# A change to a kernel

A Trainium2 kernel in raw Bass. Each change is traced through the code before it is run; then its result is given, and at the end why.

## The inputs

The reference program's inputs, by name, type and shape:

~~~text
x: float32 [1, 256, 256]
ctx_1024: float32 [1, 4096, 256]
mask_BxS2_bf1: bool [1, 4096]
L0_xattn_ln_x_g: float32 [256]
L0_xattn_ln_x_b: float32 [256]
L0_xattn_ln_l_g: float32 [256]
L0_xattn_ln_l_b: float32 [256]
L0_xattn_qn_g: float32 [64]
L0_xattn_kn_g: float32 [64]
L0_xattn_Wq: float32 [256, 1024]
L0_xattn_Wkv: float32 [256, 2048]
L0_xattn_Wout: float32 [1024, 256]
L0_xattn_bout: float32 [256]
L0_attn_Wq: float32 [256, 256]
L0_attn_bq: float32 [256]
L0_attn_Wk: float32 [256, 256]
L0_attn_bk: float32 [256]
L0_attn_Wv: float32 [256, 256]
L0_attn_bv: float32 [256]
L0_attn_Wo: float32 [256, 256]
L0_attn_bo: float32 [256]
L0_attn_Wfc: float32 [256, 256]
L0_attn_bfc: float32 [256]
L0_attn_proj: float32 [44, 16]
L0_ffn_Wg: float32 [256, 8]
L0_ffn_W1: float32 [8, 256, 1024]
L0_ffn_b1: float32 [8, 1024]
L0_ffn_W2: float32 [8, 1024, 256]
L0_ffn_b2: float32 [8, 256]
L0_ffn_Ws1: float32 [256, 1024]
L0_ffn_bs1: float32 [1024]
L0_ffn_Ws2: float32 [1024, 256]
L0_ffn_bs2: float32 [256]
~~~

## The kernel

This version passes the check below. Parts that the changes do not touch are left out, as marked.

~~~python
from contextlib import ExitStack
import concourse.bass as bass
from concourse import mybir
ALU = mybir.AluOpType
ACT = mybir.ActivationFunctionType
AX_X = mybir.AxisListType.X
F32 = mybir.dt.float32
F32R = mybir.dt.float32r
U32 = mybir.dt.uint32
P = 128
D = 256
KD = D // P
NQ = 256
QT = NQ // P
# ... lines 15 to 17 left out
H = 16
# ... lines 19 to 28 left out
DHP = 16
# ... lines 30 to 32 left out
VW = DHP + 1
# ... lines 34 to 94 left out
def perceiver_kernel(nc, a, out):
    with ExitStack() as outer:
        def sem(name):
            return outer.enter_context(nc.semaphore(name))
# ... lines 99 to 101 left out
        ident = keep("ident", [P, P])
# ... lines 103 to 106 left out
        attention(nc, sem, a, x_res, ident, ones, neg_half, fw, ew)
        with ExitStack() as scope:
            ew.rest(lambda name, shape, dt=F32: scope.enter_context(nc.sbuf_tensor(name, shape, dt)))
            performer(nc, sem, a, x_res, ident, ones, neg_half, fw, ew)
            experts(nc, sem, a, x_res, out, ident, neg_half, ew)
# ... lines 112 to 114 left out
        last = nc.tensor.matmul(out, stationary(k, s), moving(k, m), start=n == 0, stop=n == len(terms) - 1)
# ... lines 116 to 119 left out
def attention(nc, sem, a, x_res, ident, ones, neg_half, fw, ew):
    FIRST = 2 * NU + 2
    with ExitStack() as ctx:
# ... lines 123 to 140 left out
        q_parts = ring(2, "q_parts", [P, 2, 2, NQ], F32R)
# ... lines 142 to 149 left out
        probs = ring(4, "probs", [P, 2, 2, NQ])
        probs_sum = ring(2, "probs_sum", [P, 2, 2, NQ])
        heads_out, inverse = [affine[b][:].rearrange("p k i n -> p k (i n)") for b in range(2)]
# ... lines 153 to 156 left out
        s_ps = [[ctx.enter_context(nc.psum_tensor(f"s_ps{h}{c}", [P, 2, NQ], F32)) for c in range(2)] for h in range(2)]
        o_ps = [ctx.enter_context(nc.psum_tensor(f"o_ps{b}", [P, 2, NQ], F32)) for b in range(2)]
# ... lines 159 to 177 left out
        kept_done, totals_done, inverse_done, out_kept, y_done, y_added = (
            sem("kept_done"), sem("totals_done"), sem("inverse_done"), sem("out_kept"), sem("y_done"), sem("y_added"))
# ... lines 180 to 259 left out
        def _(sp):
# ... lines 261 to 303 left out
            for h in range(H // KD):
                sp.dma_start(fw.proj_bd[DHP * h:DHP * (h + 1), h, :], a["L0_attn_proj"]).then_inc(fw.proj_in, 16)
# ... lines 306 to 315 left out
        def _(pe):
# ... lines 317 to 331 left out
            def transpose_z(u):
# ... lines 333 to 338 left out
                for k in range(KD):
                    for i in range(2):
                        last = nc.tensor.transpose(zt_ps(u, k)[:, i * P:(i + 1) * P], z[u % 2][:, i, k * P:(k + 1) * P], ident[:])
# ... lines 342 to 353 left out
            def transpose_q(t):
                pe.wait_ge(qn_done, t + 1)
                for i in range(2):
                    for j in range(QT):
                        last = nc.tensor.transpose(q_ps(t, i)[:, j * P:(j + 1) * P], qn[:, j, i, :], ident[:])
                last.then_inc(qt_done, 1)
            def transpose_k(n):
# ... lines 361 to 368 left out
                for j in range(2):
                    last = nc.tensor.transpose(kt_ps(n)[:, j * P:(j + 1) * P], kn_at(n)[:, j].rearrange("p c d -> p (c d)"), ident[:])
# ... lines 371 to 438 left out
            keep_busy(nc, s_ps[1][1][:, 0, 0:P], ident[:], ident[:], 14)
            transpose_z(0)
            keep_busy(nc, s_ps[1][1][:, 0, 0:P], ident[:], ident[:], 12)
# ... lines 442 to 507 left out
            keep_busy(nc, o_ps[0][:, 0, :], ident[:], fw.w["Wq"][:, 0, :], 4)
        @block.scalar
        def _(act):
# ... lines 511 to 525 left out
            def gain(u):
# ... lines 527 to 539 left out
                nc.scalar.activation(xn[:, 2 * u:2 * u + 2, :, 0, :].rearrange("p i k n -> p k i n"), affine[u % 2][:], ACT.Copy).then_inc(xn_hi, 1)
            def queries_hi(t):
# ... lines 542 to 544 left out
                nc.scalar.activation(wq[:, :, 0, :], wq_raw[:], ACT.Copy).then_inc(wq_hi, 1)
# ... lines 546 to 549 left out
            def keep_qt(t):
                act.wait_ge(qt_done, t + 1)
                nc.scalar.activation(q_parts[t % 2][:, :, 0, :], o_ps[t % 2][:], ACT.Copy, scale=gqk_col[:]).then_inc(qt_hi, 1)
# ... lines 553 to 558 left out
            def keep_raw(n):
                if kn_prior[n] is not None:
                    act.wait_ge(kt_done, kn_prior[n] + 1)
                nc.scalar.activation(kn_at(n).rearrange("p j c d -> p (j c d)"), kv_ps[n % 2][:, 0, :], ACT.Copy).then_inc(raw_done, 1)
            def keep_v(n):
# ... lines 564 to 567 left out
                nc.scalar.activation(v_at(n).rearrange("p j c d -> p (j c d)"), kv_ps[n % 2][:, 1, :],
                                     ACT.Copy, scale=tile_mask[:, t:t + 1]).then_inc(v_kept, 1)
            def keep_kt(n):
# ... lines 571 to 577 left out
                nc.scalar.activation(kt_at(n)[:, 0, :], kt_ps(n), ACT.Copy).then_inc(kt_hi, 1)
# ... lines 579 to 585 left out
            def keep_sums(g):
# ... lines 587 to 589 left out
                if g < NPASS - 1:
                    nc.scalar.activation(heads_out, o_ps[g % 2][:], ACT.Copy).then_inc(kept_done, 1)
                else:
                    for j in range(2):
                        nc.scalar.activation(heads_out[:, j, :], o_ps[g % 2][:, j, :], ACT.Copy).then_inc(kept_done, 1)
            def weights_hi(g):
                act.wait_ge(w_in, 32 * (g + 1))
                nc.scalar.activation(w_quad[g % 2][:, :, 0, :], w_raw[:], ACT.Copy).then_inc(w_hi, 1)
# ... lines 598 to 693 left out
        def _(dve):
# ... lines 695 to 719 left out
            def offset(u):
# ... lines 721 to 724 left out
                nc.vector.scalar_tensor_tensor(mean_off[b][:], mean_var[b][:, 0, 0:1], -1.0, rstd[b][:, 0:1], ALU.mult, ALU.mult).then_inc(off_done, 1)
            def center(u):
# ... lines 727 to 729 left out
                nc.vector.tensor_scalar(z[b][:, 1, :], source(u)[:, 1, :], mean_var[b][:, 1, 0:1], rstd[b][:, 1:2],
                                        ALU.subtract, ALU.mult).then_inc(z_second, 1)
# ... lines 732 to 745 left out
            def scale_q(t):
                dve.wait_ge(q_rms_done, t + 1)
                nc.vector.scalar_tensor_tensor(qn[:].rearrange("p j i (c d) -> p (j i c) d", d=DH),
                                               q_rms[:].unsqueeze(2).to_broadcast([P, 2 * 4, DH]), 1.0 / RMS_FLOOR,
                                               o_ps[t % 2][:].rearrange("p j (h d) -> p (j h) d", d=DH), ALU.min, ALU.mult).then_inc(qn_done, 1)
            def qt_rest(t):
                dve.wait_ge(qt_hi, t + 1)
                nc.vector.scalar_tensor_tensor(q_parts[t % 2][:, :, 1, :], o_ps[t % 2][:], gqk_col[:], q_parts[t % 2][:, :, 0, :].bitcast(F32),
                                               ALU.mult, ALU.subtract).then_inc(qt_lo, 1)
            def scale_k(n):
# ... lines 756 to 764 left out
                nc.vector.scalar_tensor_tensor(kn_at(n), k_rms[n % 2][:].unsqueeze(3).to_broadcast([P, 2, 2, DH]), 1.0 / RMS_FLOOR,
                                               k_rows, ALU.min, ALU.mult).then_inc(kn_done, 1)
            def add_weights(n, c):
# ... lines 768 to 772 left out
                if t == 0:
                    if g >= 2:
                        dve.wait_ge(totals_done, g - 1)
                    nc.vector.tensor_scalar(total, probs_at(n)[:, :, c, :], seen, None, ALU.mult).then_inc(sum_done, 1)
                else:
                    nc.vector.scalar_tensor_tensor(total, probs_at(n)[:, :, c, :], seen, total, ALU.mult, ALU.add).then_inc(sum_done, 1)
# ... lines 779 to 786 left out
            def normalise(g, part):
# ... lines 788 to 791 left out
                nc.vector.reciprocal(inverse[:, j, half], totals_ps(g)[:, j, half]).then_inc(inverse_done, 1)
                dve.wait_ge(inverse_done, 4 * g + part + 1)
                nc.vector.tensor_tensor(heads_out[:, j, half], heads_out[:, j, half], inverse[:, j, half], ALU.mult).then_inc(out_kept, 1)
# ... lines 795 to 799 left out
            def add_heads():
                added = NPASS - 1
                dve.wait_ge(y_added, added)
                for j in range(2):
                    dve.wait_ge(totals_done, NPASS + j)
                    nc.vector.reciprocal(inverse_q[:, j], totals_q(j)).then_inc(inverse_done, 1)
                    dve.wait_ge(inverse_done, 4 * (NPASS - 1) + j + 1)
                    dve.wait_ge(y_done, NPASS + j)
                    for c in range(2):
                        for i in range(QT):
                            if j or c:
                                dve.wait_ge(y_added, added - 1)
                            nc.vector.scalar_tensor_tensor(x_res[:, i, :], head_ps(j, c, i), inverse_q[:, j, i, c:c + 1], x_res[:, i, :],
                                                           ALU.mult, ALU.add).then_inc(y_added, 1)
# ... lines 814 to 830 left out
            nc.vector.scalar_tensor_tensor(gqk_col[:], gq_col[:, 0:1], DH ** -0.5, gq_col[:, 1:2], ALU.mult, ALU.mult).then_inc(col_done, 1)
            link(nc.vector.scalar_tensor_tensor(gqk[:], gq[:, 0, :], DH ** -0.5, gq[:, 1, :], ALU.mult, ALU.mult))
# ... lines 833 to 839 left out
            link(nc.vector.scalar_tensor_tensor(bound[:, 0:DH], gqk[:], -1.0, gqk[:], ALU.mult, ALU.max))
# ... lines 841 to 845 left out
            link(nc.vector.tensor_scalar(bound[:, DH + 1:DH + 2], bound[:, DH:DH + 1], float(DH), -EXP_ROOM, ALU.mult, ALU.add))
            nc.vector.tensor_scalar(minus_bound[:], bound[:, DH + 1:DH + 2], 0.0, -1.0, ALU.max, ALU.mult).then_inc(bound_done, 1)
# ... lines 848 to 907 left out
            for e in range(FIRST, STEPS - 4, 4):
# ... lines 909 to 931 left out
                if e == FIRST:
                    dve.wait_ge(bout_in, 16)
                    nc.vector.tensor_tensor(x_res[:], x_res[:], bout[:].unsqueeze(1).to_broadcast([P, QT, D]), ALU.add).then_inc(bout_added, 1)
# ... lines 935 to 959 left out
        def _(pool):
# ... lines 961 to 966 left out
            def root_of(u):
                pool.wait_ge(aggr_done, u + 1)
                if u == 0:
                    nc.gpsimd.tensor_scalar(var_eps[u % 2][:], mean_var[u % 2][:, :, 1], 1.0 + LN_EPS, LN_EPS ** 2, ALU.mult, ALU.add).then_inc(eps_done, 1)
# ... lines 971 to 980 left out
            nc.gpsimd.memset(neg_half[:], -0.5).then_inc(const_done, 1)
            nc.gpsimd.memset(ident[:], 0.0).then_inc(ident_zeroed, 1)
            pool.wait_ge(ident_zeroed, 1)
            nc.gpsimd.affine_select(out=ident[:], in_=ident[:], compare_op=ALU.not_equal, fill=1.0,
                                    base=0, pattern=[[-1, P]], channel_multiplier=1).then_inc(ident_done, 1)
            pool.wait_ge(const_done, 1)
            root_of(0)
            root_of(1)
            nc.gpsimd.memset(ones[:], 1.0).then_inc(const_done, 1)
            root_q(0)
            root_of(2)
            root(0)
            root(1)
            root(2)
            root_of(3)
            root(3)
            root_of(4)
            nc.gpsimd.memset(fw.proj_bd[:], 0.0).then_inc(fw.blocks_zeroed, 1)
            nc.gpsimd.memset(fw.diag_bd[:], 0.5 * DHP ** -0.5).then_inc(fw.blocks_started, 1)
            nc.gpsimd.memset(fw.pair_mask[:], 1.0).then_inc(fw.blocks_started, 1)
            for m in range(FIRST // 2):
                e = 2 * m
                if m:
                    root(e + 2)
                    root(e + 3)
                if m and m + 2 in unit_of:
                    root_of(unit_of[m + 2])
                if m == query_pair(1, 0):
                    root_q(1)
                if m == 10:
                    pool.wait_ge(fw.blocks_started, 2)
                    for k, (tile, pattern, rows_of) in enumerate(((fw.diag_bd, [[-DHP, H // KD]], DHP), (fw.pair_mask, [[-M, 2], [0, VW]], M))):
                        nc.gpsimd.affine_select(out=tile[:], in_=tile[:], compare_op=ALU.is_ge, fill=0.0, base=0,
                                                pattern=pattern, channel_multiplier=1).then_inc(fw.blocks_half, 1)
                        pool.wait_ge(fw.blocks_half, 1 + k)
                        nc.gpsimd.affine_select(out=tile[:], in_=tile[:], compare_op=ALU.is_ge, fill=0.0, base=rows_of - 1,
                                                pattern=[[-s, c] for s, c in pattern], channel_multiplier=-1).then_inc(fw.blocks_done, 1)
            root(FIRST + 2)
            root(FIRST + 3)
            for e in range(FIRST, STEPS - 4, 4):
                root(e + 4)
                root(e + 5)
                if e in query_at:
                    root_q(query_at[e])
                root(e + 6)
                root(e + 7)
def row_norm(nc, dve, own, eps_done, root_done, src, dst, stats, mean_var, var_eps, rstd):
    for j in range(QT):
        last = nc.vector.bn_stats(stats[:, j, :], src[:, j, :])
    last.then_inc(own, 1)
    dve.wait_ge(own, 1)
    for j in range(QT):
        last = nc.vector.bn_aggr(mean_var[:, j, :], stats[:, j, :])
    last.then_inc(own, 1)
    dve.wait_ge(own, 2)
    nc.vector.tensor_scalar_add(var_eps[:], mean_var[:, :, 1], LN_EPS).then_inc(eps_done, 1)
    dve.wait_ge(root_done, 1)
    for j in range(QT):
        last = nc.vector.tensor_scalar(dst[:, j, :], src[:, j, :], mean_var[:, j, 0:1], rstd[:, j:j + 1],
                                       ALU.subtract, ALU.mult)
    return last
def performer(nc, sem, a, x_res, ident, ones, neg_half, fw, ew):
    HH = H // KD
    EW = HH * M
    QUERY, KEY = 0, 1
    with ExitStack() as ctx:
        def sb(name, shape, dt=F32):
            return ctx.enter_context(nc.sbuf_tensor("f_" + name, shape, dt))
        w, columns, spread = fw.w, fw.columns, fw.spread
        stats, mean_var, var_eps, rstd = sb("stats", [P, QT, 6]), sb("mean_var", [P, QT, 2]), sb("var_eps", [P, QT]), sb("rstd", [P, QT])
        z, zt = sb("z", [P, QT, D]), sb("zt", [P, KD, NQ])
        proj_bd, diag_bd, pair_mask = fw.proj_bd, fw.diag_bd, fw.pair_mask
        qk_t = sb("qk_t", [P, 2, KD, 2, NQ], F32R)
        proj_p = sb("proj_p", [P, 2, EW], F32R)
        qk_sq = sb("qk_sq", [P, 2, KD, NQ])
        v_one = sb("v_one", [P, QT, H, VW])
        feat_eps = sb("feat_eps", [P, PAIR])
        top = sb("top", [P, 2, QT * KD, HH])
        top_key = sb("top_key", [P, 2, H])
        less = sb("less", [P, 2, QT * KD, HH])
# ... lines 1061 to 1067 stand in the diff
            sem("f_own"), sem("f_eps_done"), sem("f_root_done"), sem("f_z_done"), sem("f_zt_done"), sem("f_zt_kept"))
        k_done, q_done, v_done = sem("f_k_done"), sem("f_q_done"), sem("f_v_done")
        k_kept, q_kept, k_lo, q_lo, v_kept = sem("f_k_kept"), sem("f_q_kept"), sem("f_k_lo"), sem("f_q_lo"), sem("f_v_kept")
        proj_scaled, proj_hi, proj_split, ones_set = sem("f_proj_scaled"), sem("f_proj_hi"), sem("f_proj_split"), sem("f_ones_set")
        k_exponents, q_exponents = sem("f_k_exponents"), sem("f_q_exponents")
        key_tops, key_top, key_top_all = sem("f_key_tops"), sem("f_key_top"), sem("f_key_top_all")
        k_less, q_less, k_shifted, q_shifted = sem("f_k_less"), sem("f_q_less"), sem("f_k_shifted"), sem("f_q_shifted")
        k_feats, q_feats = sem("f_k_feats"), sem("f_q_feats")
# ... lines 1076 to 1081 stand in the diff
            return ps[:, (6 if n == QUERY else 4) + half, 0:NQ]
        def v_ps(j):
            return ps[:, 2 * j:2 * j + 2, 360:360 + P]
        def bank(n, j, half):
            return (4 if n == QUERY else 0) + 2 * j + half
        def exponents(n, j):
            b = bank(n, j, 0)
            return ps[:, b:b + 2, 0:EW].rearrange("p b (h m) -> p b h m", m=M)
        def fc_ps(j):
            return ps[:, 7 if j else 0, 0:D]
# ... lines 1092 to 1097 stand in the diff
        def _(sp):
            sp.dma_start(ew.w1_raw[1][:], a["ffn_W1"][1].rearrange("(k p) f -> p k f", p=P)).then_inc(ew.w1_in[1], 16)
            sp.dma_start(ew.w2_raw[1][:], a["ffn_W2"][1].rearrange("(t p) n -> p t n", p=P)).then_inc(ew.w2_in[1], 16)
        @block.gpsimd
        def _(pool):
            pool.wait_ge(eps_done, 1)
            nc.gpsimd.tensor_tensor(rstd[:], var_eps[:], neg_half[:, 0:QT], ALU.pow).then_inc(root_done, 1)
            pool.wait_ge(ew.w1_hi, 1)
            pool.wait_ge(zt_kept, 1)
            pool.wait_ge(proj_split, 1)
            nc.gpsimd.tensor_tensor(ew.w1_first[:, :, 1, :], ew.w1_raw[0][:], ew.w1_first[:, :, 0, :].bitcast(F32),
                                    ALU.subtract).then_inc(ew.w1_lo, 1)
            pool.wait_ge(key_top, 1)
            nc.gpsimd.partition_all_reduce(top_key[:, 1, :], top_key[:, 0, :], P, bass.bass_isa.ReduceOp.max).then_inc(key_top_all, 1)
            nc.gpsimd.iota(ew.number[:], [[1, E]], base=0, channel_multiplier=0).then_inc(ew.numbered, 1)
        @block.tensor
        def _(pe):
            def busy(bank, count):
                keep_busy(nc, ps[:, bank, 0:D], ident[:], w["Wq"][:, 0, :], count)
            def transposed(n, name, done):
                for half in range(KD):
                    for k in range(KD):
                        last = nc.tensor.matmul(qt_ps(n, half), w[name][:, k, half * P:(half + 1) * P],
                                                zt[:, k, :], start=k == 0, stop=k == KD - 1)
                    last.then_inc(done, 1)
            def exponents_of(n, parts_done, done):
                for j in range(QT):
                    for half in range(KD):
                        if j == 0:
                            pe.wait_ge(parts_done, half + 1)
                        b = ps[:, bank(n, j, half)]
                        part_products(nc, b[:, 0:EW], lambda k, s: qk_t[:, n, half, s, j * P:(j + 1) * P],
                                      lambda k, s: proj_p[:, s, :], 1)
                        last = nc.tensor.matmul(b[:, EW:EW + HH], qk_sq[:, n, half, j * P:(j + 1) * P],
                                                diag_bd[:], start=True, stop=True)
                    last.then_inc(done, 1)
            pe.wait_ge(fw.w_in, 16 * len(w))
            busy(7, 6)
            pe.wait_ge(z_done, 1)
            for k in range(KD):
                for j in range(QT):
                    last = nc.tensor.transpose(ps[:, k, j * P:(j + 1) * P], z[:, j, k * P:(k + 1) * P], ident[:])
            last.then_inc(zt_done, 1)
            busy(7, 2)
            pe.wait_ge(zt_kept, 1)
            transposed(KEY, "Wk", k_done)
            transposed(QUERY, "Wq", q_done)
            pe.wait_ge(proj_split, 1)
            pe.wait_ge(fw.blocks_done, 2)
            exponents_of(KEY, k_lo, k_exponents)
            pe.wait_ge(q_lo, KD)
            exponents_of(QUERY, q_lo, q_exponents)
            pe.wait_ge(key_top, 1)
            for j in range(QT):
                for half in range(KD):
                    for k in range(KD):
                        last = nc.tensor.matmul(v_ps(j)[:, half, :], zt[:, k, j * P:(j + 1) * P], w["Wv"][:, k, half * P:(half + 1) * P],
                                                start=k == 0, stop=k == KD - 1)
            last.then_inc(v_done, 1)
            pe.wait_ge(q_shifted, 1)
            busy(5, 2)
            for j in range(QT):
                pe.wait_ge(q_shifted, 2)
                pe.wait_ge(q_feats, j + 1)
                for g in range(NPAIR):
                    at = g * NQ + j * P
                    last = nc.tensor.transpose(ps[0:PAIR, 4 + at // 512, at % 512:at % 512 + P],
                                               feats[:, QUERY, j, g * PAIR:(g + 1) * PAIR], ident[:])
            last.then_inc(qp_done, 1)
            pe.wait_ge(k_shifted, 1)
            pe.wait_ge(v_kept, 1)
            for j in range(QT):
                nc.tensor.matmul(ps[0:PAIR, 0, 0:NPAIR * 2 * VW], feat_eps[:], v_one[:, j].rearrange("p h d -> p (h d)"),
                                 start=j == 0, stop=False, skip_group_check=True)
            for j in range(QT):
                pe.wait_ge(k_feats, j + 1)
                for g in range(NPAIR):
                    last = nc.tensor.matmul(ps[0:PAIR, 0, g * 2 * VW:(g + 1) * 2 * VW], feats[:, KEY, j, g * PAIR:(g + 1) * PAIR],
                                            v_one[:, j, 2 * g:2 * g + 2, :].rearrange("p h d -> p (h d)"),
                                            start=False, stop=j == QT - 1, skip_group_check=True)
            last.then_inc(context_done, 1)
            busy(1, 1)
            pe.wait_ge(qp_kept, 1)
            pe.wait_ge(context_kept, 1)
            for half in range(KD):
                for g in range(4 * half, 4 * half + 4):
                    last = nc.tensor.matmul(ps[head_rows(g), 1 + half, 0:NQ], k_ctx[:, g].rearrange("f c d -> f (c d)"),
                                            qp_t[:, g * NQ:(g + 1) * NQ], start=True, stop=True, skip_group_check=True,
                                            tile_position=(0, 32 * (g % 4)))
                last.then_inc(sums_done, 1)
            pe.wait_ge(context_kept, 2)
            for half in range(KD):
                for g in range(4 * half, 4 * half + 4):
                    last = nc.tensor.matmul(ps[head_rows(g), 3 + half, 0:NQ], kv_ctx[:, g].rearrange("f c d -> f (c d)"),
# ... lines 1192 to 1199 stand in the diff
                    last = nc.tensor.matmul(ps[:, 5 + half, 0:NQ], w["Wo"][:, k, half * P:(half + 1) * P], o_t[:, k, :],
# ... lines 1201 to 1208 stand in the diff
                    last = nc.tensor.matmul(fc_ps(j), h_t[:, k, j * P:(j + 1) * P], w["Wfc"][:, k, :],
                                            start=False, stop=k == KD - 1)
                    if k == KD - 1:
                        last.then_inc(fc_done, 1)
            busy(3, 1)
        @block.scalar
        def _(act):
            act.wait_ge(ew.w1_in[0], 16)
            nc.scalar.activation(ew.w1_first[:, :, 0, :], ew.w1_raw[0][:], ACT.Copy).then_inc(ew.w1_hi, 1)
            act.wait_ge(ew.w2_in[0], 16)
            nc.scalar.activation(ew.w2_first[:, :, 0, :], ew.w2_raw[0][:], ACT.Copy).then_inc(ew.w2_hi, 1)
            act.wait_ge(fw.bias_in, 16 * 5)
            def parts(n, name, done, kept):
                for half in range(KD):
                    act.wait_ge(done, half + 1)
                    nc.scalar.activation(qk_t[:, n, half, 0, :], qt_ps(n, half), ACT.Identity, bias=columns[name][:, half:half + 1])
                    nc.scalar.activation(qk_sq[:, n, half, :], qt_ps(n, half), ACT.Square,
                                         bias=columns[name][:, half:half + 1]).then_inc(kept, 1)
            def exponentials(n, shifted, done):
                for j in range(QT):
                    act.wait_ge(shifted, j + 1)
                    nc.scalar.activation(feats[:, n, j], feats[:, n, j], ACT.Exp).then_inc(done, 1)
            parts(KEY, "bk", k_done, k_kept)
            parts(QUERY, "bq", q_done, q_kept)
            exponentials(QUERY, q_shifted, q_feats)
            exponentials(KEY, k_shifted, k_feats)
# ... lines 1235 to 1240 stand in the diff
        @block.vector
        def _(dve):
            flat = proj_bd[:].rearrange("p h m -> p (h m)")
            for j in range(QT):
                last = nc.vector.bn_stats(stats[:, j, :], x_res[:, j, :])
            last.then_inc(own, 1)
            dve.wait_ge(own, 1)
            for j in range(QT):
                last = nc.vector.bn_aggr(mean_var[:, j, :], stats[:, j, :])
            last.then_inc(own, 1)
            dve.wait_ge(own, 2)
            nc.vector.tensor_scalar_add(var_eps[:], mean_var[:, :, 1], LN_EPS).then_inc(eps_done, 1)
            dve.wait_ge(fw.proj_in, 16 * HH)
            nc.vector.tensor_scalar_mul(flat, flat, DHP ** -0.25).then_inc(proj_scaled, 1)
            nc.vector.memset(feat_eps[:], FEAT_EPS).then_inc(ones_set, 1)
            dve.wait_ge(root_done, 1)
            for j in range(QT):
                last = nc.vector.tensor_scalar(z[:, j, :], x_res[:, j, :], mean_var[:, j, 0:1], rstd[:, j:j + 1], ALU.subtract, ALU.mult)
            last.then_inc(z_done, 1)
            dve.wait_ge(proj_scaled, 1)
            nc.vector.tensor_copy(proj_p[:, 0, :], flat).then_inc(proj_hi, 1)
            dve.wait_ge(zt_done, 1)
            nc.vector.tensor_copy(zt[:], ps[:, 0:KD, 0:NQ]).then_inc(zt_kept, 1)
            dve.wait_ge(proj_hi, 1)
            nc.vector.tensor_tensor(proj_p[:, 1, :], flat, proj_p[:, 0, :].bitcast(F32), ALU.subtract).then_inc(proj_split, 1)
            nc.vector.memset(v_one[:], 1.0).then_inc(ones_set, 1)
            dve.wait_ge(fw.bias_in, 16 * 5)
            def lo_parts(n, name, kept, done):
                for half in range(KD):
                    dve.wait_ge(kept, half + 1)
                    nc.vector.scalar_tensor_tensor(qk_t[:, n, half, 1, :], qt_ps(n, half), columns[name][:, half:half + 1],
                                                   qk_t[:, n, half, 0, :].bitcast(F32), ALU.add, ALU.subtract).then_inc(done, 1)
            def shift(n, j, done):
                nc.vector.tensor_tensor(feats[:, n, j].rearrange("p (k h m) -> p k h m", k=KD, m=M), exponents(n, j),
                                        less[:, n, 2 * j:2 * j + 2].unsqueeze(3).to_broadcast([P, KD, HH, M]), ALU.subtract).then_inc(done, 1)
            lo_parts(KEY, "bk", k_kept, k_lo)
            lo_parts(QUERY, "bq", q_kept, q_lo)
            for j in range(QT):
                dve.wait_ge(k_exponents, j + 1)
                nc.vector.reduce_max(top[:, KEY, 2 * j:2 * j + 2], exponents(KEY, j), AX_X).then_inc(key_tops, 1)
            dve.wait_ge(key_tops, 2)
            nc.vector.tensor_tensor(top_key[:, 0, :], top[:, KEY, 0:KD].rearrange("p k h -> p (k h)"),
                                    top[:, KEY, KD:2 * KD].rearrange("p k h -> p (k h)"), ALU.max).then_inc(key_top, 1)
            for j in range(QT):
                dve.wait_ge(q_exponents, j + 1)
                last = nc.vector.reduce_max(top[:, QUERY, 2 * j:2 * j + 2], exponents(QUERY, j), AX_X)
            last.then_inc(own, 1)
            dve.wait_ge(own, 3)
            nc.vector.tensor_tensor(less[:, QUERY], diagonal(QUERY), top[:, QUERY], ALU.add).then_inc(q_less, 1)
            dve.wait_ge(q_less, 1)
            for j in range(QT):
                shift(QUERY, j, q_shifted)
            dve.wait_ge(v_done, 1)
            dve.wait_ge(ones_set, 2)
            for j in range(QT):
                last = nc.vector.tensor_tensor(v_one[:, j, :, 0:DHP].rearrange("p (k h) d -> p k h d", k=KD),
                                               v_ps(j).rearrange("p k (h d) -> p k h d", d=DHP),
                                               spread["bv"][:].rearrange("p (k h d) -> p k h d", k=KD, d=DHP), ALU.add)
            last.then_inc(v_kept, 1)
            dve.wait_ge(key_top_all, 1)
            nc.vector.tensor_tensor(less[:, KEY].rearrange("p (j k) h -> p j (k h)", j=QT).rearrange("p j (k h) -> p j k h", k=KD),
                                    diagonal(KEY).rearrange("p (j k) h -> p j k h", j=QT),
                                    top_key[:, 1, :].rearrange("p (k h) -> p k h", k=KD).unsqueeze(1).to_broadcast([P, QT, KD, HH]),
                                    ALU.add).then_inc(k_less, 1)
            dve.wait_ge(k_less, 1)
            for j in range(QT):
                shift(KEY, j, k_shifted)
            dve.wait_ge(qp_done, 1)
            nc.vector.tensor_scalar_add(qp_t[:], ps[0:PAIR, 4:8].rearrange("p b n -> p (b n)"), FEAT_EPS).then_inc(qp_kept, 1)
            dve.wait_ge(fw.blocks_done, 2)
            dve.wait_ge(context_done, 1)
            sums = ps[0:PAIR, 0, 0:NPAIR * 2 * VW].rearrange("p (g c d) -> p g c d", g=NPAIR, d=VW)
            mask = pair_mask[:, :, 0:DHP].unsqueeze(1).to_broadcast([PAIR, NPAIR, 2, DHP])
# ... lines 1314 to 1324 stand in the diff
                                    ALU.subtract).then_inc(ew.w1_lo, 1)
            for j in range(QT):
                dve.wait_ge(fc_done, j + 1)
                last = nc.vector.scalar_tensor_tensor(x_res[:, j, :], fc_ps(j), 0.0, x_res[:, j, :], ALU.max, ALU.add)
            last.then_inc(own, 1)
            dve.wait_ge(own, 4)
def experts(nc, sem, a, x_res, out, ident, neg_half, ew):
    E1 = E + 1
    BANKS = FT * NQ // 512
    FB = FT // BANKS
    FH = FT // 2
    with ExitStack() as ctx:
        def sb(name, shape, dt=F32):
            return ctx.enter_context(nc.sbuf_tensor("e_" + name, shape, dt))
        def pair(name, shape, dt=F32):
            return [sb(f"{name}{b}", shape, dt) for b in range(2)]
        w1_raw, w2_raw = ew.w1_raw, ew.w2_raw
        b1 = pair("b1_now", [P, FT])
        w1 = [ew.w1_first, ew.w1_second]
        w2 = [ew.w2_first, sb("w2_second", [P, FT, 2, D], F32R)]
        b2 = sb("b2", [E1, D])
        wg = sb("wg", [P, KD, E])
        stats, mean_var, var_eps, rstd = sb("stats", [P, QT, 6]), sb("mean_var", [P, QT, 2]), sb("var_eps", [P, QT]), sb("rstd", [P, QT])
        z, zt = sb("z", [P, QT, D]), sb("zt", [P, KD, NQ])
        zp = sb("zp", [P, KD, 2, NQ], F32R)
        logit_top, neg_top = sb("logit_top", [P, QT, 8]), sb("neg_top", [P, QT])
        gate_exp, gate_sum, gate_inv = sb("gate_exp", [P, QT, E]), sb("gate_sum", [P, QT]), sb("gate_inv", [P, QT])
        gate = sb("gate", [P, QT, E])
        best, best_at = sb("best", [P, QT, 8]), sb("best_at", [P, QT, 8], U32)
        best_f, two = sb("best_f", [P, QT, 2]), sb("two", [P, QT, 4])
        number_f = sb("number_f", [P, E])
        picked = sb("picked", [P, QT, 2, E])
        share = sb("share", [P, QT, E1])
        share_t = sb("share_t", [E1, NQ])
        act_f = sb("act_f", [P, FT, NQ])
        act_p = sb("act_p", [P, 2, FT, NQ], F32R)
        h_ps = ctx.enter_context(nc.psum_tensor("e_h_ps", [P, FT, NQ], F32))
        y_ps = [ctx.enter_context(nc.psum_tensor(f"e_y_ps{b}", [P, QT, D], F32)) for b in range(2)]
        gate_ps = ctx.enter_context(nc.psum_tensor("e_gate_ps", [P, 512], F32))
        bias_ps = ctx.enter_context(nc.psum_tensor("e_bias_ps", [P, QT, D], F32))
        w1_in, w2_in, w1_hi, w1_lo, w2_hi, w2_lo = ew.w1_in, ew.w2_in, ew.w1_hi, ew.w1_lo, ew.w2_hi, ew.w2_lo
        b1_kept, b2_in, wg_in = sem("e_b1_kept"), sem("e_b2_in"), sem("e_wg_in")
        own, eps_done, root_done, z_done, zt_done, zt_kept = (
            sem("e_own"), sem("e_eps_done"), sem("e_root_done"), sem("e_z_done"), sem("e_zt_done"), sem("e_zt_kept"))
        zp_hi, zp_done, logits_done, neg_done, gate_exp_done = (
            sem("e_zp_hi"), sem("e_zp_done"), sem("e_logits_done"), sem("e_neg_done"), sem("e_gate_exp_done"))
        share_done, share_t_done, share_t_kept, bias_done = (
            sem("e_share_done"), sem("e_share_t_done"), sem("e_share_t_kept"), sem("e_bias_done"))
        up_done, silu_done, act_hi, act_lo, down_done, added = (
            sem("e_up_done"), sem("e_silu_done"), sem("e_act_hi"), sem("e_act_lo"), sem("e_down_done"), sem("e_added"))
        first_rows, row_added, stored = sem("e_first_rows"), sem("e_row_added"), sem("e_stored")
        block = ctx.enter_context(nc.Block())
        def last_ps(j):
            return y_ps[(E1 - 1) % 2][:, 0, :] if j == 0 else bias_ps[:, 1, :]
        @block.sync
        def _(sp):
            sp.dma_start(wg[:], a["L0_ffn_Wg"].rearrange("(k p) e -> p k e", p=P)).then_inc(wg_in, 16)
            sp.dma_start(b2[:], a["ffn_b2"]).then_inc(b2_in, 16)
            def load(t):
                e = bass.ds(t.n, 1)
                sp.wait_ge(w1_lo, t.n - 1)
                sp.dma_start(w1_raw[t.slot][:], a["ffn_W1"][e].rearrange("e (k p) f -> p (e k) f", p=P)).then_inc(w1_in[t.slot], 16)
                sp.wait_ge(w2_lo, t.n - 1)
                sp.dma_start(w2_raw[t.slot][:], a["ffn_W2"][e].rearrange("e (t p) n -> p (e t) n", p=P)).then_inc(w2_in[t.slot], 16)
            run(sp, load, 2, E1, 2)
            rows_out = out.rearrange("o (j p) d -> j p (o d)", p=P)
            for j in range(QT):
                sp.wait_ge(row_added, j + 1)
                sp.dma_start(rows_out[j], x_res[:, j, :]).then_inc(stored, 16)
            sp.wait_ge(stored, 16 * QT)
        @block.gpsimd
        def _(pool):
            pool.wait_ge(eps_done, 1)
            nc.gpsimd.tensor_tensor(rstd[:], var_eps[:], neg_half[:, 0:QT], ALU.pow).then_inc(root_done, 1)
            def lo1(t):
                pool.wait_ge(w1_hi, t.n + 1)
                nc.gpsimd.tensor_tensor(w1[t.slot][:, :, 1, :], w1_raw[t.slot][:], w1[t.slot][:, :, 0, :].bitcast(F32),
                                        ALU.subtract).then_inc(w1_lo, 1)
                biases(t)
            def biases(t):
# ... lines 1405 to 1411 left out
        def _(pe):
            keep_busy(nc, h_ps[:, 0, :], ident[:], x_res[:, 0, :], 7)
            pe.wait_ge(z_done, 1)
            for k in range(KD):
                for j in range(QT):
                    last = nc.tensor.transpose(y_ps[k][:, 0, j * P:(j + 1) * P], z[:, j, k * P:(k + 1) * P], ident[:])
                last.then_inc(zt_done, 1)
            keep_busy(nc, h_ps[:, 0, :], ident[:], x_res[:, 0, :], 2)
# ... lines 1420 to 1470 left out
            for j in range(QT):
                last = nc.tensor.transpose(bias_ps[0:E1, j, 0:P], share[:, j, :], ident[:])
# ... lines 1473 to 1482 left out
        def _(act):
            def hi1(t):
# ... lines 1485 to 1487 left out
                nc.scalar.activation(w1[t.slot][:, :, 0, :], w1_raw[t.slot][:], ACT.Copy).then_inc(w1_hi, 1)
            def hi2(t):
# ... lines 1490 to 1492 left out
                nc.scalar.activation(w2[t.slot][:, :, 0, :], w2_raw[t.slot][:], ACT.Copy).then_inc(w2_hi, 1)
# ... lines 1494 to 1507 left out
            nc.scalar.activation(zp[:, 1, 0, :], y_ps[1][:, 0, :], ACT.Copy).then_inc(zp_hi, 1)
            act.wait_ge(zt_kept, 1)
            nc.scalar.activation(zp[:, 0, 0, :], y_ps[0][:, 0, :], ACT.Copy).then_inc(zp_hi, 1)
# ... lines 1511 to 1520 left out
        def _(dve):
# ... lines 1522 to 1539 left out
            def add(t):
# ... lines 1541 to 1543 left out
                for j in range(QT):
                    last = nc.vector.scalar_tensor_tensor(x_res[:, j, :], y_ps[t.slot][:, j, :], share[:, j, bass.ds(t.n, 1)],
                                                          x_res[:, j, :], ALU.mult, ALU.add)
# ... lines 1547 to 1566 left out
            link(nc.vector.reciprocal(gate_inv[:], gate_sum[:]))
            for j in range(QT):
                link(nc.vector.tensor_scalar(gate[:, j, :], gate_exp[:, j, :], gate_inv[:, j:j + 1], None, ALU.mult))
# ... lines 1570 to 1574 left out
            link(nc.vector.reciprocal(two[:, :, 1], two[:, :, 0]))
            link(nc.vector.memset(share[:], SHARED))
            for j in range(QT):
                link(nc.vector.tensor_scalar(two[:, j, 2:4], best[:, j, 0:2], two[:, j, 1:2], None, ALU.mult))
                for c in range(2):
                    link(nc.vector.tensor_scalar(picked[:, j, c, :], number_f[:], best_f[:, j, c:c + 1],
                                                 two[:, j, 2 + c:3 + c], ALU.is_equal, ALU.mult))
# ... lines 1582 to 1597 left out
            for j in range(QT):
# ... lines 1599 to 1602 left out
                nc.vector.scalar_tensor_tensor(x_res[:, j, :], last_ps(j), share[:, j, E1 - 1:E1],
                                               x_res[:, j, :], ALU.mult, ALU.add).then_inc(row_added, 1)
def kernel(**inputs):
# ... lines 1606 to 1612 left out
    out = nc.dram_tensor("out", (1, NQ, D), F32, kind="ExternalOutput").ap()
# ... lines 1614 to 1626 left out
~~~

## The check

Each version is built for the chip and then run in the instruction-level simulator with its race detector on. The run must end, and the outputs must be finite and agree with the reference within bounds. A version can fail by a data race, a semaphore race, a deadlock, NaN or inf, wrong values, a read of memory that it has not written, or a refusal by the build. The simulator fills memory that was never written with NaN and refuses most reads of bytes that still belong to an earlier tile. The race detector takes semaphore waits and drains, with what follows from them, as order. Queue order serves between TensorE's matmuls and transposes, except in the row-tile case below; on another engine it does not order a compute instruction's write after an earlier compute instruction's read, whatever the distance. It also counts as data races, when nothing orders them, two engines on one PSUM bank and 32-partition quadrant, reads included; two matmuls from different row tiles of one tiling mode into one bank and quadrant; and two Pool instructions in which different Q7 cores both read or both write the same 16 partitions, the cores being counted from each operand's start partition. A wait on an engine's compute instruction covers its earlier compute instructions. Most reads of SBUF or PSUM bytes last written under another tensor's name are refused, padding included.

## Change 1, to the kernel above

~~~diff
--- before.py
+++ after.py
@@ -1061,7 +1061,9 @@
         feats = sb("feats", [P, 2, QT, KD * EW])
         kv_ctx, k_ctx = sb("kv_ctx", [PAIR, NPAIR, 2, DHP]), sb("k_ctx", [PAIR, NPAIR, 2, DHP])
         qp_t = sb("qp_t", [PAIR, NPAIR * NQ])
-        inverse = sb("inverse", [P, KD, NQ])
+        sums_s, o_s = sb("sums_s", [P, KD, NQ]), sb("o_s", [P, KD, NQ])
+        inverse = sb("inverse", [P, KD, QT, HH])
+        inverse_rows = sb("inverse_rows", [P, KD, QT, HH, DHP])
         o_t, h_t = sb("o_t", [P, KD, NQ]), sb("h_t", [P, KD, NQ])
         ps = ctx.enter_context(nc.psum_tensor("f_ps", [P, 8, 512], F32))
         own, eps_done, root_done, z_done, zt_done, zt_kept = (
@@ -1076,6 +1078,8 @@
         context_done, qp_done, context_kept, qp_kept = (
             sem("f_context_done"), sem("f_qp_done"), sem("f_context_kept"), sem("f_qp_kept"))
         sums_done, o_done, inverse_done, ot_kept = sem("f_sums_done"), sem("f_o_done"), sem("f_inverse_done"), sem("f_ot_kept")
+        sums_kept, sums_turned, inverse_spread, inverse_turned, o_kept = (
+            sem("f_sums_kept"), sem("f_sums_turned"), sem("f_inverse_spread"), sem("f_inverse_turned"), sem("f_o_kept"))
         ht_done, ht_kept, fc_done = sem("f_ht_done"), sem("f_ht_kept"), sem("f_fc_done")
         block = ctx.enter_context(nc.Block())
         def qt_ps(n, half):
@@ -1092,6 +1096,8 @@
         def diagonal(n):
             b = bank(n, 0, 0)
             return ps[:, b:b + 4, EW:EW + HH]
+        def sums_by_query(half):
+            return ps[:, 1 + half, NQ:2 * NQ]
         def head_rows(g):
             return slice(32 * (g % 4), 32 * (g % 4 + 1))
         @block.sync
@@ -1192,8 +1198,19 @@
                                             qp_t[:, g * NQ:(g + 1) * NQ], start=True, stop=True, skip_group_check=True,
                                             tile_position=(0, 32 * (g % 4)))
                 last.then_inc(o_done, 1)
+                pe.wait_ge(sums_kept, half + 1)
+                for j in range(QT):
+                    last = nc.tensor.transpose(sums_by_query(half)[:, j * P:(j + 1) * P], sums_s[:, half, j * P:(j + 1) * P], ident[:])
+                last.then_inc(sums_turned, 1)
             for j in range(QT):
                 nc.tensor.matmul(fc_ps(j), ones[0:1, :], spread["bfc"][0:1, :], start=True, stop=False)
+            for half in range(KD):
+                pe.wait_ge(inverse_spread, half + 1)
+                for j in range(QT):
+                    last = nc.tensor.transpose(ps[:, 1 + half, j * P:(j + 1) * P],
+                                               inverse_rows[:, half, j].rearrange("p h d -> p (h d)"), ident[:])
+                last.then_inc(inverse_turned, 1)
+            busy(3, 1)
             for k in range(KD):
                 pe.wait_ge(ot_kept, k + 1)
                 for half in range(KD):
@@ -1201,8 +1218,6 @@
                                             start=k == 0, stop=k == KD - 1)
                     if k == KD - 1:
                         last.then_inc(ht_done, 1)
-                if k == 0:
-                    busy(3, 2)
             for k in range(KD):
                 pe.wait_ge(ht_kept, k + 1)
                 for j in range(QT):
@@ -1235,6 +1250,12 @@
             act.wait_ge(ew.w1_in[1], 16)
             nc.scalar.activation(ew.w1_second[:, :, 0, :], ew.w1_raw[1][:], ACT.Copy).then_inc(ew.w1_hi, 1)
             for half in range(KD):
+                act.wait_ge(sums_done, half + 1)
+                nc.scalar.activation(sums_s[:, half, :], ps[:, 1 + half, 0:NQ], ACT.Copy).then_inc(sums_kept, 1)
+            for half in range(KD):
+                act.wait_ge(o_done, half + 1)
+                nc.scalar.activation(o_s[:, half, :], ps[:, 3 + half, 0:NQ], ACT.Copy).then_inc(o_kept, 1)
+            for half in range(KD):
                 act.wait_ge(ht_done, half + 1)
                 nc.scalar.activation(h_t[:, half, :], ps[:, 5 + half, 0:NQ], ACT.Identity,
                                      bias=columns["bo"][:, half:half + 1]).then_inc(ht_kept, 1)
@@ -1314,11 +1335,15 @@
             nc.vector.tensor_tensor(k_ctx[:], sums[:, :, :, DHP:VW].to_broadcast([PAIR, NPAIR, 2, DHP]), mask, ALU.mult).then_inc(context_kept, 1)
             nc.vector.tensor_tensor(kv_ctx[:], sums[:, :, :, 0:DHP], mask, ALU.mult).then_inc(context_kept, 1)
             for half in range(KD):
-                dve.wait_ge(sums_done, half + 1)
-                nc.vector.reciprocal(inverse[:, half, :], ps[:, 1 + half, 0:NQ]).then_inc(inverse_done, 1)
+                dve.wait_ge(sums_turned, half + 1)
+                by_query = sums_by_query(half).rearrange("p (j h d) -> p j h d", j=QT, d=DHP)
+                nc.vector.reciprocal(inverse[:, half], by_query[:, :, :, 0]).then_inc(inverse_done, 1)
                 dve.wait_ge(inverse_done, half + 1)
-                dve.wait_ge(o_done, half + 1)
-                nc.vector.tensor_tensor(o_t[:, half, :], ps[:, 3 + half, 0:NQ], inverse[:, half, :], ALU.mult).then_inc(ot_kept, 1)
+                nc.vector.tensor_copy(inverse_rows[:, half], inverse[:, half].unsqueeze(3).to_broadcast([P, QT, HH, DHP])).then_inc(inverse_spread, 1)
+            for half in range(KD):
+                dve.wait_ge(inverse_turned, half + 1)
+                dve.wait_ge(o_kept, half + 1)
+                nc.vector.tensor_tensor(o_t[:, half, :], o_s[:, half, :], ps[:, 1 + half, 0:NQ], ALU.mult).then_inc(ot_kept, 1)
             dve.wait_ge(ew.w1_hi, 2)
             dve.wait_ge(ew.w1_lo, 1)
             nc.vector.tensor_tensor(ew.w1_second[:, :, 1, :], ew.w1_raw[1][:], ew.w1_second[:, :, 0, :].bitcast(F32),
~~~

### Trace

1. The hunks in order.
- Hunk 1: adds SBUF `sums_s`, `o_s` [128,2,256]; `inverse` becomes [128,2,2,8]; adds `inverse_rows` [128,2,2,8,16].
- Hunk 2: semaphores `sums_kept`, `sums_turned`, `inverse_spread`, `inverse_turned`, `o_kept`.
- Hunk 3: `sums_by_query(half)` is bank 1+half, columns 256:512.
- Hunk 4: PE transposes `sums_s` into banks 1, 2 (columns 256:512), later `inverse_rows` into banks 1, 2 (columns 0:256), then `busy(3, 1)`.
- Hunk 5: removes `busy(3, 2)` from the `Wo` loop at k == 0.
- Hunk 6: ACT copies bank 1+half to `sums_s` and bank 3+half to `o_s`.
- Hunk 7: DVE takes the reciprocal of `by_query[:, :, :, 0]`, spreads it, and multiplies `o_s` by bank 1+half.

2. Constants: KD = 2, QT = 2, NQ = 256, HH = 16 // 2 = 8, DHP = 16, and HH·DHP = 128. The banks 4:8 hold NPAIR·NQ = 2048 columns, so NPAIR = 8, which agrees with g in 0..7. `by_query` splits 256 into j = 2, d = 16, h = 8, matching `inverse[:, half]` [128,2,8]. `inverse_rows[:, half, j]` flattens to 128 columns, a square transpose. The new SBUF is about 4 KiB net per partition (2048 + 2048 + 1024·2 + 128 − 2048 bytes). The total cannot be formed from the printed lines.

3. Values. In the sums matmul, partition 32·(g%4) + 16c + d of bank 1+half holds the sum for head 2(g%4)+c, since `k_ctx` broadcasts `sums[..., DHP:VW]` over d under `mask`. The base took a reciprocal of every row, so every d carries the sum. After the transpose, column j·128 + h·16 + 0 is head h for query tile j. `inverse_rows` is [query, h, d], and transposing it back into columns j·128 gives [h·16+d, query], the layout of `o_s`. The arithmetic matches the base.

4. First writers. `sums_s[:, half]` is written by ACT, with `sums_kept` = half+1 before `pe.wait_ge(sums_kept, half + 1)`. `o_s` is written by ACT before `dve.wait_ge(o_kept, half + 1)`. `inverse[:, half]` is written by the reciprocal, and `dve.wait_ge(inverse_done, half + 1)` precedes the copy on the same engine. `inverse_rows` is written before `pe.wait_ge(inverse_spread, half + 1)`. Every new name is written before its first read. Operands: ACT reads PSUM and writes SBUF, and each DVE instruction has at most one PSUM tensor input, as the Trainium skill, "PSUM — Partial Sum Buffer", requires. All transposes are fp32.

5. Banks 1 and 2, both trips. Does ACT's read of bank 1 meet a PE write? PE writes bank 1 (sums_done = 1), then bank 2, then bank 3. Its next write to bank 1 is the transpose after `sums_kept` ≥ 1, so the copy has finished. For half 1, `sums_kept` ≥ 2 guards bank 2 the same way. DVE reads columns 256:512 after `sums_turned`, which follows ACT's read through the PE wait, so ACT and DVE do not share the bank. PE's second transpose into bank 1 waits on `inverse_spread` ≥ 1. That increment is on the `tensor_copy` after the reciprocal, and a wait on a compute instruction covers that engine's earlier compute instructions. The final DVE read follows `inverse_turned`. After it, the only later PE writes are to banks 3, 5, 6, 0 and 7. Banks 1 and 2 close.

6. Deadlock? PE: o_done 1, waits sums_kept 1, sums_turned 1, o_done 2, waits sums_kept 2, sums_turned 2, fc seeds, waits inverse_spread 1 and 2, waits ot_kept. ACT: waits `ew.w1_in[1]` (DMA issued at block start), sums_done 1 and 2, o_done 1 and 2, then ht_done. Both sums_done increments come before any new PE wait. DVE: sums_turned 1, 2, then inverse_turned and o_kept. o_kept 2 needs o_done 2, which needs only sums_kept 1. No cycle exists. Each new semaphore has one incrementing engine and counts 1, 2 in program order, so no wait can be met by a different increment.

7. Bank 4 and the fc seeds. ACT reads `ps[:, 4, 0:NQ]` after o_done 2. PE does not write bank 4 again in the block. The seeds write banks 0 and 7 under waits that are unchanged (`context_kept` 2, `qp_kept` 1). The transposes clear written-bits only in banks 1 and 2, so the fc groups in banks 0 and 7 are untouched.

8. The moved warm-up on bank 3. `busy(bank, count)` calls `keep_busy(nc, ps[:, bank, 0:D], ident[:], w["Wq"][:, 0, :], count)`. The body of `keep_busy` is left out. It takes a PSUM region, `ident` and a weight slice in matmul order and is issued in the PE block, so it is a PE write to bank 3, columns 0:256, all four quadrants. In the base, `busy(3, 2)` stood after `pe.wait_ge(ot_kept, 1)`, and `ot_kept` 1 was the DVE read of `ps[:, 3, 0:NQ]`. That wait was what made it safe. Now `busy(3, 1)` stands before `pe.wait_ge(ot_kept, k + 1)`, and the reader of bank 3 is `nc.scalar.activation(o_s[:, half, :], ps[:, 3 + half, 0:NQ], ACT.Copy).then_inc(o_kept, 1)` at half 0.

9. Is that ACT read ordered before the PE write? The PE waits ahead of `busy(3, 1)` are as follows.
- `sums_kept` ≥ 2 is ACT's second sums copy. It covers ACT instructions before it, and the `o_s` copies come after it.
- `inverse_spread` ≥ 1, 2 comes from DVE, whose waits so far are `sums_turned` and `inverse_done`. These lead back to PE and to `sums_kept` only. DVE first waits on `o_kept` in the second loop, after both `inverse_spread` increments.
- PE never waits on `o_kept` directly. It learns of it only through `ot_kept` ≥ 1, which it waits for after `busy(3, 1)`.
In the other direction, ACT's read waits only on `o_done` ≥ 1, which precedes the warm-up. So the ACT read of bank 3, columns 0:256, and the PE write to the same bytes have no semaphore chain either way. In time the copy will probably finish first, but the detector counts waits, not timing. The same PSUM page states that a PE write and an ACT read of one bank and quadrant collide, and this pair also overlaps in bytes.

10. Remaining places. The final `busy(3, 1)` at the end of the PE block comes after `ot_kept` 1 and 2, which follow `o_kept`, so it is ordered. The `Wo` matmuls into banks 5 and 6 wait on `ot_kept` as before. Removing `busy(3, 2)` removes no printed wait. ACT's `h_t` copies follow `ht_done` unchanged.

11. Weighing. Shapes, values, first writes, semaphores and banks 1, 2 and 4 close. One fault remains: the new `busy(3, 1)` writes bank 3 with nothing ordering it against ACT's copy into `o_s[:, 0, :]`. It is missing from the wait graph on every schedule, so the race detector should report it. A wrong value would arise only if the write overtook the read. The remaining risk is a build refusal for SBUF space, which cannot be summed. The forecast is a data race on PSUM bank 3.

Verdict before the run: it fails with a data race (chance of passing: 6 in 100).

### Result

The version failed with a data race.

~~~text
PsumBankConflict: PSUM bank conflict (core 0): PE WRITE(f_ps) and the earlier Activation READ(f_ps) both use PSUM bank 3, partitions 0-31, and nothing orders them: the earlier instruction is Activation instruction #843 and engine PE is only synchronized with Activation instructions through #842.
Prior Instruction I-10211 : ACT Activation wait:S[f_o_done]>=1 out=[dt.float32@f_o_s_set:[[512, 128], [1, 256]]] in=[dt.float32@f_ps_set+1536:[[4096, 128], [1, 256]], 0, 1, 0] func=ActivationFunctionType.Copy  update:S[f_o_kept]++1
Current Instruction I-10163 :  PE Matmult out=[dt.float32@f_ps_set+1536:[[4096, 128], [1, 256]]] in=[dt.float32@f_Wq_set:[[512, 128], [1, 256]], dt.float32@ident_set:[[128, 128], [1, 128]]] start_tensor_calc=True stop_tensor_calc=True tile_size=(128, 128) tile_position=(0, 0) 
~~~

## Trying a fix

Steps 8 and 9 found this fault. The PE Matmult is the moved `busy(3, 1)`. Activation #843 is the `o_s[:, 0, :]` copy that increments `f_o_kept`, and #842, as far as PE is synchronized, matches the second `sums_kept` copy. PE needs `o_kept` at 1 before the warm-up.

~~~diff
--- before.py
+++ after.py
@@ -1211,4 +1211,5 @@
                                                inverse_rows[:, half, j].rearrange("p h d -> p (h d)"), ident[:])
                 last.then_inc(inverse_turned, 1)
+            pe.wait_ge(o_kept, 1)
             busy(3, 1)
             for k in range(KD):
~~~

The new wait orders the bank 3 copy before the warm-up. ACT reaches that copy after `sums_done` 2 and `o_done` 1, both incremented earlier by PE, so no cycle arises. The second `o_kept` increment follows the first on ACT and cannot race with the wait. The final warm-up already follows `ot_kept`. No memory is added; the remaining risk is a second conflict or a value fault that the first report hid. Chance of passing: 93 in 100.

The patched version passed the check.

The run confirms that the wait on `o_kept` ≥ 1 is enough for the check; the patched version was not run on a chip. The patch cures the fault: it orders the bank 3 copy before the warm-up and keeps every line of the change. Placing the warm-up after `pe.wait_ge(ot_kept, k + 1)`, as the removed `busy(3, 2)` was, would also order it, through DVE's wait on `o_kept`.

## Why change 1 failed

The rule is in the message and in the Trainium skill, "PSUM — Partial Sum Buffer": two engines on one bank and quadrant need a semaphore between them. That page reports `PSUM_COLLISION` and wrong reads on trn2. Before the change, `ot_kept` ≥ 1, raised after the DVE read of bank 3, stood ahead of `busy(3, 2)`. A late copy would also pick up the warm-up product; how often the timing allows this was not measured.

The trace in hindsight. Steps 8 and 9 decided it, and their conclusion holds. Step 9 names only the PE and DVE waits of the changed part; the earlier ones reach only ACT instructions that come before the `o_s` copies, so they order nothing here either.

One sentence of step 11 is false: "A wrong value would arise only if the write overtook the read." By the PSUM page cited above, a read that merely overlaps the PE write in time on the same bank and quadrant can already return wrong data.

Step 8 rested on the left-out body of `keep_busy`; the message confirms a matmul with `f_Wq` and `ident` into bank 3. NPAIR = 8 in step 2 was inferred. The build succeeded, so the space doubt is closed. The pass of the patched version is in line with steps 3 to 7 and 10.

To carry over. When a change moves a warm-up matmul or hands a PSUM read to another engine, list every access by another engine to the warm-up's bank and quadrants, reads and writes, and confirm that waits order each against the warm-up, one way or the other. A wait that covers only an earlier instruction of that engine does not order the access.
